# A change to a kernel

A Trainium2 kernel in raw Bass. Each change is traced through the code before it is run; then its result is given, and at the end why.

## The kernel

This version passes the check below. Parts that the changes do not touch are left out, as marked.

~~~python
import concourse.bass as bass
from concourse import mybir
from contextlib import ExitStack
def early_fusion_kernel(nc: bass.Bass, patches, txt, convT, conv_bias, cls, pos, inT, dw_rows, dw_b, xpT, dtT, dt_b,
                        a_logs, d_skip, outT, router_w, router_b, w1, w2, w3, out):
    f32, bf16, u32, i32 = mybir.dt.float32, mybir.dt.bfloat16, mybir.dt.uint32, mybir.dt.int32
    ALU, ACT, AX = mybir.AluOpType, mybir.ActivationFunctionType, mybir.AxisListType
    B = patches.shape[0]
    KC = patches.shape[2]
    NPOS = patches.shape[3]
    NTXT = txt.shape[1]
    D = txt.shape[2]
    DH = D // 2
    L = NPOS + NTXT
    J = outT.shape[1]
    NS = a_logs.shape[2]
    RANK = (dtT.shape[0] - 64) if dtT.shape[0] > 64 else dtT.shape[0]
    E = router_w.shape[2]
    HID = w1.shape[3]
    HC = HID // 128
    T = B * L
    EPS = 1e-5
    ROWS = [(NPOS + 1) // 2, NPOS // 2, NTXT]
    OFF = [0, ROWS[0], NPOS]
    R0 = ROWS[0]
    NT = 3 * B
    NX = ((T + 127) // 128 * 128 - E) // 128 + E
    NH = NT // 2
    h0_d = nc.dram_tensor("h0", (B, R0, 3 * D), f32, kind="Internal").ap()
    xh_d = nc.dram_tensor("rows", (T + 128, 2 * D), f32, kind="Internal").ap()
    bc_d = nc.dram_tensor("bc_rows", (2, 4 * NS, L), f32, kind="Internal").ap()
    top = ExitStack()
    with top:
        def sem(name):
            return top.enter_context(nc.semaphore(name))
        def sb(stack, name, shape, dt=f32):
            return stack.enter_context(nc.sbuf_tensor(name, shape, dt))
        def ps(stack, name, shape):
            return stack.enter_context(nc.psum_tensor(name, shape, f32))
        ident = sb(top, "ident", [128, 128])
        zero_s = sb(top, "zero_s", [128, D])
        lg = sb(top, "lg", [128, NT, E])
        tri = sb(top, "tri", [128, 128])
        ones = sb(top, "ones", [128, 128])
        cols = sb(top, "cols", [128, 128])
        tok1 = sb(top, "tok1", [128, NT])
        dummy1 = sb(top, "dummy1", [128, 1])
        outside = sb(top, "outside", [128, 3])
        prio = sb(top, "prio", [128, E])
        start_f = sb(top, "start_f", [1, NX])
        rb_s = sb(top, "rb_s", [128, E])
        xh = [sb(top, f"xh{p}", [R0, 3, 2 * D]) for p in range(2)]
# ... lines 53 to 83 left out
        UN = 2 * NS
        LP = L + 1
        POOL_N = [n for n in range(NS - 2) if n % 3 == 1]
        NP = len(POOL_N)
        ND = NS - NP
        RING = 4
        RINGP = 2
        HALVES = [(0, 512), (512, J * L)]
        SLOTS = 8
        AHEAD = 4
# ... lines 94 to 116 left out
        s3 = ExitStack()
# ... lines 118 to 122 left out
        best = sb(s3, "best", [128, NT])
        prob = sb(s3, "prob", [128, NT])
        onehot = sb(s3, "onehot", [128, NT, E])
        place = sb(s3, "place", [128, NT, E])
        cnt = sb(s3, "cnt", [128, E, NT + 1])
        keep = sb(s3, "keep", [128, E, NT + 1])
        cum = sb(s3, "cum", [128, E, NT + 1])
# ... lines 130 to 134 left out
        row_f = sb(s3, "row_f", [128, NT])
        tile_f = sb(s3, "tile_f", [128, NT])
        texp = sb(s3, "texp", [1, NX])
        texp_i = sb(s3, "texp_i", [1, NX], i32)
        RQ = 8
        pick_row = [sb(s3, f"pick_row{n}", [128, 128]) for n in range(RQ)]
        pick_tile = [sb(s3, f"pick_tile{n}", [128, 2, NX]) for n in range(RQ)]
        empty = sb(s3, "empty", [128, NX])
        idx_f = sb(s3, "idx_f", [128, NX])
        idx_u = sb(s3, "idx_u", [128, NX], u32)
        prob_s = sb(s3, "prob_s", [128, NX])
        NXS = 6
        NOS = 3
        xs = [sb(s3, f"xs{n}", [128, 2 * D]) for n in range(NXS)]
        xsT = [sb(s3, f"xsT{p}", [DH, 2, 128]) for p in range(2)]
        g1 = [sb(s3, f"g1_{p}", [128, HID]) for p in range(2)]
        act_s = [sb(s3, f"act_s{p}", [128, HID]) for p in range(2)]
        actT = [sb(s3, f"actT{p}", [128, HC, 128]) for p in range(2)]
        ys = [sb(s3, f"ys{p}", [128, D], bf16) for p in range(2)]
        o_s = [sb(s3, f"o_s{n}", [128, D]) for n in range(NOS)]
# ... lines 155 to 161 left out
        rank_ps, cnt_ps, inv_ps = up_ps[:, 0, :, :], up_ps[:, 1, :, :], dn_ps
# ... lines 163 to 197 left out
        xh_out = [sem(f"xh_out{p}") for p in range(2)]
        consts = sem("consts")
        pad_out = sem("pad_out")
        ln2 = sem("ln2")
        wr_in = sem("wr_in")
        route = sem("route")
        mark_ok = sem("mark_ok")
        rexp = sem("rexp")
        rank_ok = sem("rank_ok")
        row_ok = sem("row_ok")
        tile_ok = sem("tile_ok")
        inv_ok = sem("inv_ok")
        idx_ok = sem("idx_ok")
        xs_in = [sem(f"xs_in{n}") for n in range(NXS)]
        xsT_ps = sem("xsT_ps")
# ... lines 213 to 223 left out
        W2_DMAS = 11
        W3_DMAS = 3
        SET2 = 14
        CONSTS = 12
        ROUTE_HOT = 7
        ROUTE_SLOT = 27
        block = top.enter_context(nc.Block())
        USES = [(1, "x", 0, 0), (2, "x", 1, 0), (3, "x", 2, 0), (7, "o", 0, 0), (7, "o", 1, 0), (9, "e", 0, 0),
                (10, "e", 1, 0), (12, "s", 0, 0), (13, "o", 2, 0), (15, "dt", 0, 0), (16, "bc", 0, 0),
# ... lines 233 to 235 left out
        def nth(kind, j):
            return [(u[1], u[2], u[3]) for u in USES].index((kind, j, 0))
        X_LAST, O_LAST, S_LAST, E_LAST = nth("x", 2), nth("o", 2), nth("s", 1), nth("e", 1)
        BC, Z_LAST, T_LAST = nth("bc", 0), nth("z", 2), nth("t", 1)
        AHEAD_OF = {"s": -2, "l": -2, "o": -1, "z": 0, "x": 1, "dt": 1, "bc": 1, "p": 1, "e": 2, "t": 2}
        SG_AT, SILU_AT, GATE_AT, DELTA0_AT, DELTA1_AT = (5, 6, 8, 10), 11, 0, 24, 0
        SOFT_AT = {20: (0, 0), 21: (0, 1), 30: (1, 0), 31: (1, 1)}
        LN_AT = {13: (0, 3), 14: (3, 4), 15: (4, 6), 16: (6, 7), 18: (7, 11), 24: (11, 13)}
        LN_OPS = 13
        LN2_AT = {14: (0, 1), 16: (1, 2), 22: (2, 3), 23: (3, 5), 26: (5, 6), 27: (6, 7), 29: (7, 8), 31: (8, 12)}
        LN2_OPS = 12
        def first_uses(b):
            return [u[1:] for u in USES if u[1] in ("e", "t")] if b is not None else []
        NO = 3
        FRONT = [u[1:] for u in USES if AHEAD_OF[u[1]] == 1]
        BEFORE = [(0, u) for u in first_uses(0)] + [(0, u) for u in FRONT] + [(1, u) for u in first_uses(1)]
        AFTER = [(B - 2, ("s", 0, 0)), (B - 2, ("s", 1, 0)), (B - 2, ("l", 0, 0)), (B - 1, ("o", 0, 0)), (B - 1, ("o", 1, 0)),
                 (B - 1, ("o", 2, 0)), (B - 1, ("s", 0, 0)), (B - 1, ("s", 1, 0)), (B - 1, ("l", 0, 0))]
        def active(i, kind):
            return 0 <= i + AHEAD_OF[kind] < B
        def number(i, n):
            if not isinstance(i, int):
                return number(2, 0) - 2 * len(USES) + len(USES) * i + n
            held = sum(active(b, u[1]) for b in range(i) for u in USES)
            return len(BEFORE) + held + sum(active(i, u[1]) for u in USES[:n] if i < B)
        def bank(i, n, par):
            return number(i if isinstance(i, int) else 4 + par, n) % 2
        def uses_at(i, unit):
            return [(n, kind, j, k) for n, (a, kind, j, k) in enumerate(USES)
                    if a == unit and (not isinstance(i, int) or active(i, kind))]
        def before_number(b, kind, j):
            return [(a, u[0], u[1]) for a, u in BEFORE].index((b, kind, j))
        def is_first(i):
            return isinstance(i, int) and i == 0
        def is_last(i):
            return isinstance(i, int) and i == B - 1
        def has(i, kind):
            return not isinstance(i, int) or active(i, kind)
        def on_pool(u):
            return u % NS in POOL_N
        def on_dve(u):
            return not on_pool(u)
        def dve_units(i, u):
            return 2 * ND * i + sum(1 for v in range(u) if not on_pool(v))
        def pool_units(i, u):
            return 2 * NP * i + sum(1 for v in range(u) if on_pool(v))
        def unit_at(i, u):
            return (i + u // UN, u % UN)
        def is_unit(i, u):
            i, u = unit_at(i, u)
            return not isinstance(i, int) or 0 <= i < B
        def all_batches(eng, body):
            body(0, 0, 0)
            body(1, 1, 0)
            with eng.Fori(1, (B - 4) // 2) as g:
                body(2 * g, 0, g)
                body(2 * g + 1, 1, g)
            for i in range(B - 4, B):
                body(i, i % 2, i // 2)
        @block.sync
        def _(sp):
            def load_xt(b):
                sp.dma_start(xt[:, :, :], patches[b]).then_inc(xt_in, 16)
            def load_txt(b):
                sp.dma_start(h0[0:NTXT, 2, :], txt[b]).then_inc(txt_in, 16)
            sp.dma_start(convT_s[:, :, :], convT).then_inc(w1_in, 16)
            load_xt(0)
            sp.dma_start(posb[:, 0, :], pos[0:R0]).then_inc(w1_in, 16)
            sp.dma_start(posb[0:ROWS[1], 1, :], pos[R0:NPOS]).then_inc(w1_in, 16)
            sp.dma_start(emb_bias[1:R0, 0, :], conv_bias[0:R0 - 1]).then_inc(w1_in, 16)
            sp.dma_start(emb_bias[0:1, 0, :], cls).then_inc(w1_in, 16)
            sp.dma_start(emb_bias[0:ROWS[1], 1, :], conv_bias[0:ROWS[1]]).then_inc(w1_in, 16)
            sp.wait_ge(clear1, 2)
            load_txt(0)
# ... lines 310 to 314 left out
            def store_h0(b):
                sp.wait_ge(ln1, LN_OPS * b + 2)
                sp.dma_start(h0_d[b], h0[:, :, :].rearrange("r t d -> r (t d)")).then_inc(h0_out, 16)
            def next_txt(b):
                sp.wait_ge(ln1, LN_OPS * b)
                load_txt(b)
            def fill_pads():
                sp.wait_ge(consts, 1)
                for a in range(2):
                    sp.dma_start(xh_d[T:T + 128, D * a:D * a + D], zero_s[:, :]).then_inc(pad_out, 16)
                sp.dma_start(rb_s[:, :], router_b).then_inc(wr_in, 16)
            def load_res(i, p):
                sp.dma_start(xh[p][:, :, D:2 * D], h0_d[i].rearrange("r (t d) -> r t d", t=3)).then_inc(hres_in[p], 16)
            def store_xh(b, p):
                sp.wait_ge(ln2, LN2_OPS * b + LN2_OPS)
                for t in range(3):
                    sp.dma_start(xh_d[bass.ds(L * b + OFF[t], ROWS[t]), :], xh[p][0:ROWS[t], t, :]).then_inc(xh_out[p], 16)
            def store_bc(b, p, count):
                sp.wait_ge(misc_free, count)
                sp.dma_start(bc_d[p], bc_sb[:, :]).then_inc(bc_out, 16)
            def load_bc(i, k, p):
                j, n = (i, 0) if k == 1 else (i - 1, NS)
                if not is_first(i):
                    sp.wait_ge(dbu_ok, UN * j + n)
                if k == 0:
                    sp.wait_ge(bc_out, 16 * i + 16)
                sp.dma_start(b_all[k][:, :, :], bc_d[p, 2 * NS * k:2 * NS * k + NS].unsqueeze(0)
                             .to_broadcast([128, NS, L])).then_inc(b_in[k], 16)
                if not is_first(i):
                    sp.wait_ge(hc_free, dve_units(j, n) + 1)
                sp.dma_start(c_all[k][:, :, :], bc_d[p, 2 * NS * k + NS:2 * NS * k + 2 * NS].unsqueeze(0)
                             .to_broadcast([128, NS, L])).then_inc(c_in[k], 16)
            def body(i, p, g):
                load_bc(i, 1, p)
                if has(i, "s"):
                    store_xh(i - 2, p)
                    sp.wait_ge(xh_out[p], 48 * g)
                sp.wait_ge(h0_out, 16 * i + 16)
                load_res(i, p)
# ... lines 354 to 381 left out
            sp.wait_ge(scan_ok, UN * B)
            sp.dma_start(w3_s, w3).then_inc(w3_in, 16)
            store_xh(B - 1, 1)
        @block.gpsimd
        def _(gp):
            gp.memset(zero_s[:, :], 0.0).then_inc(consts, 1)
            gp.memset(ident[:, :], 0.0).then_inc(gp_set, 1)
            gp.memset(ones[:, :], 1.0).then_inc(gp_set, 1)
            gp.memset(outside[:, :], 0.0).then_inc(gp_set, 1)
            gp.wait_ge(gp_set, 3)
            gp.affine_select(out=ident[:, :], in_=ident[:, :], compare_op=ALU.not_equal, fill=1.0, base=0,
                             pattern=[[-1, 128]], channel_multiplier=1).then_inc(gp_set, 1)
            gp.affine_select(out=tri[:, :], in_=ones[:, :], compare_op=ALU.is_gt, fill=0.0, base=0,
                             pattern=[[1, 128]], channel_multiplier=-1).then_inc(consts, 1)
            for t in range(3):
                gp.affine_select(out=outside[:, t:t + 1], in_=outside[:, t:t + 1], compare_op=ALU.is_gt, fill=1000.0,
                                 base=ROWS[t], pattern=[[0, 1]], channel_multiplier=-1).then_inc(consts, 1)
                gp.iota(tok1[:, t:NT:3], pattern=[[L, B]], base=OFF[t] + 1, channel_multiplier=1,
                        allow_small_or_imprecise_dtypes=True).then_inc(consts, 1)
            gp.iota(start_f[:, :], pattern=[[128, NX]], base=0, channel_multiplier=0,
                    allow_small_or_imprecise_dtypes=True).then_inc(consts, 1)
            gp.iota(prio[:, :], pattern=[[-1, E]], base=E, channel_multiplier=0,
                    allow_small_or_imprecise_dtypes=True).then_inc(consts, 1)
            gp.iota(cols[:, :], pattern=[[1, 128]], base=0, channel_multiplier=0,
                    allow_small_or_imprecise_dtypes=True).then_inc(consts, 1)
            gp.iota(dummy1[:, :], pattern=[[1, 1]], base=T + 1, channel_multiplier=1,
                    allow_small_or_imprecise_dtypes=True).then_inc(consts, 1)
            gp.wait_ge(set2, SET2)
            gp.memset(dbu_s[:, :, :, 0:1], 0.0).then_inc(pads, 1)
            def delta_du(i, k):
                gp.wait_ge(sp_ln, 2 * i + k + 1)
                if not is_first(i):
                    gp.wait_ge(da_ok, UN * (i - 1) + NS * k + NS)
                gp.tensor_tensor(delta[:, k, :, :], relx[:, :, :], absx[:, :, :], ALU.add).then_inc(delta_ok, 1)
                gp.wait_ge(delta_ok, 2 * i + k + 1)
                gp.wait_ge(u_ok, i + 1)
                if not is_first(i):
                    gp.wait_ge(dbu_ok, UN * (i - 1) + NS * k + NS)
                gp.tensor_tensor(du[:, k, :, :], delta[:, k, :, :], u_s[:, :, :], ALU.mult).then_inc(du_ok, 1)
            def times_sigmoid(i):
                gp.wait_ge(sg_ok, i + 1)
                if not is_first(i):
                    gp.wait_ge(skip_ok, i)
                    gp.wait_ge(du_ok, 2 * i)
                gp.tensor_tensor(u_s[:, :, :], relx[:, :, :], absx[:, :, :], ALU.mult).then_inc(u_ok, 1)
            def times_b(i, u):
                k, n = u // NS, u % NS
# ... lines 429 to 443 left out
            def times_c(i, u):
                k, n = u // NS, u % NS
                if n == POOL_N[0]:
                    gp.wait_ge(c_in[k], 16 * i + 16)
                gp.wait_ge(scan_ok, UN * i + u + 1)
                m = pool_units(0, u)
                if not (is_first(i) and m < RINGP):
                    gp.wait_ge(hp_free, pool_units(i, u) - RINGP + 1)
                gp.tensor_tensor(hp[:, m % RINGP, :].rearrange("p (j t) -> p j t", j=J), dbu_s[:, u % SLOTS, :, 1:LP],
                                 c_all[k][:, n:n + 1, :].to_broadcast([128, J, L]), ALU.mult).then_inc(hp_full, 1)
            def body(i, p, g):
                for u in range(UN):
                    if u == DELTA1_AT:
                        delta_du(i, 1)
                    if u == SILU_AT and not is_last(i):
                        times_sigmoid(i + 1)
                    if u == DELTA0_AT and not is_last(i):
                        delta_du(i + 1, 0)
                    if u % 2 == 0 and is_unit(i, u + AHEAD):
                        times_b(*unit_at(i, u + AHEAD))
                    if u and on_pool(u - 1):
                        times_c(i, u - 1)
# ... lines 466 to 475 left out
            gp.memset(keep[:, :, 0:1], 0.0).then_inc(mark_ok, 1)
            gp.wait_ge(consts, CONSTS - 1)
            gp.wait_ge(route, ROUTE_SLOT)
            for c in range(NT):
                if c >= RQ:
                    gp.wait_ge(inv_ok, c - RQ + 1)
                gp.tensor_scalar(pick_row[c % RQ][:, :], cols[:, :], row_f[:, c:c + 1], None, ALU.is_equal)\
                  .then_inc(row_ok, 1)
            def gather(t):
                if t >= NXS:
                    gp.wait_ge(o_ok, t - NXS + 1)
                gp.indirect_dma_start(xs[t % NXS][:, :], None, xh_d,
                                      bass.IndirectOffsetOnAxis(ap=idx_u[:, t:t + 1], axis=0)).then_inc(xs_in[t % NXS], 16)
            def scatter(t):
                gp.wait_ge(o_ok, t + 1)
                if t > 0:
                    gp.wait_ge(o_out[(t - 1) % NOS], 16 * ((t - 1) // NOS) + 16)
                gp.indirect_dma_start(out, bass.IndirectOffsetOnAxis(ap=idx_u[:, t:t + 1], axis=0),
                                      o_s[t % NOS][:, :], None).then_inc(o_out[t % NOS], 16)
            gp.wait_ge(idx_ok, 3)
            for p in range(2):
                gp.wait_ge(xh_out[p], 48 * (B // 2))
            gp.wait_ge(pad_out, 32)
            for t in range(3):
                gather(t)
            for t in range(NX + 2):
# ... lines 502 to 505 left out
            for n in range(NOS):
                gp.wait_ge(o_out[n], 16 * len(range(n, NX, NOS)))
        @block.scalar
        def _(act):
            act.preload_act_table_set("natural_log_exp_and_others")
            act.wait_ge(clear1, 6)
            def take(count, bk, kind, j, k, b, p):
                act.wait_ge(misc_full, count + 1)
                m = misc[:, bk, :]
                if kind == "x":
                    if j == 0 and not is_first(b):
                        act.wait_ge(delta_ok, 2 * b)
                    act.activation(relx[:, j, :], m[:, 0:L], ACT.Identity, bias=dwb[:, j:j + 1]).then_inc(misc_free, 1)
                elif kind == "o":
                    act.activation(xh[p][0:ROWS[j], j, D:2 * D], m[0:ROWS[j], 0:D], ACT.Copy,
                                   accum_out=lst2[0:ROWS[j], 0, j:j + 1]).then_inc(misc_free, 1)
                elif kind == "s":
                    act.activation(x2T[:, j, :], m[0:DH, 0:L], ACT.Copy).then_inc(misc_free, 1)
# ... lines 524 to 585 left out
            def norm2(b, p, a, z, o_last):
                c = LN2_OPS * b
                mean, rstd, shift = lst2[:, 1, :], lst2[:, 4, :], lst2[:, 5, :]
                for op in range(a, z):
                    if op == 0:
                        act.wait_ge(misc_free, o_last + 1)
                        act.activation(mean, lst2[:, 0, :], ACT.Copy, scale=-1.0 / D).then_inc(ln2, 1)
                    elif op < 4:
                        t = op - 1
                        act.wait_ge(ln2, c + 1)
                        act.activation(junk[0:ROWS[t], t, :], xh[p][0:ROWS[t], t, D:2 * D], ACT.Square,
                                       bias=mean[0:ROWS[t], t:t + 1], accum_out=lst2[0:ROWS[t], 2, t:t + 1]).then_inc(ln2, 1)
                    elif op == 4:
                        act.wait_ge(ln2, c + 4)
                        act.activation(lst2[:, 3, :], lst2[:, 2, :], ACT.Ln, scale=1.0 / D, bias=c_eps[:, :]).then_inc(ln2, 1)
                    elif op == 5:
                        act.wait_ge(ln2, c + 5)
                        act.activation(rstd, lst2[:, 3, :], ACT.Exp, scale=-0.5).then_inc(ln2, 1)
                    elif op < 9:
                        t = op - 6
                        act.wait_ge(ln2, c + 6)
                        act.activation(shift[:, t:t + 1], mean[:, t:t + 1], ACT.Copy, scale=rstd[:, t:t + 1]).then_inc(ln2, 1)
                    else:
                        t = op - 9
                        act.wait_ge(ln2, c + 9)
                        act.activation(xh[p][0:ROWS[t], t, 0:D], xh[p][0:ROWS[t], t, D:2 * D], ACT.Identity,
                                       scale=rstd[0:ROWS[t], t:t + 1], bias=shift[0:ROWS[t], t:t + 1]).then_inc(ln2, 1)
            def soft(nxt, k, step):
                c = 4 * (2 * nxt + k)
                if step == 0:
                    act.wait_ge(sp_exp, c + 3)
                    act.activation(absx[:, :, :], absx[:, :, :], ACT.Exp, scale=-1.0).then_inc(sp_exp, 1)
                else:
                    act.wait_ge(sp_exp, c + 4)
                    act.activation(absx[:, :, :], absx[:, :, :], ACT.Ln, bias=1.0).then_inc(sp_ln, 1)
# ... lines 621 to 680 left out
            for n, (b, (kind, j, k)) in enumerate(AFTER):
                c = number(B, 0) + n
                take(c, c % 2, kind, j, k, b, b % 2)
                if kind == "o" and j == 2:
                    norm2(b, b % 2, 0, LN2_OPS, c)
            act.wait_ge(route, 4)
            act.activation(lt[:, :, :], lt[:, :, :], ACT.Exp).then_inc(rexp, 1)
            def xsT_copy(t):
                act.wait_ge(xsT_ps, t + 1)
                if t >= 2:
                    act.wait_ge(up_ok, t - 1)
                act.activation(xsT[t % 2][:, :, :], tr3[0:DH, t % 2, 0:256].rearrange("p (a b) -> p a b", a=2),
                               ACT.Copy).then_inc(xsT_ok, 1)
# ... lines 694 to 710 left out
        def _(pe):
# ... lines 712 to 777 left out
            def sums_after(u):
                return [v for v in (u - 1, u - 3) if 0 <= v < UN and on_pool(v) == (v == u - 3)]
            LATE = [v for u in range(UN, UN + 3) for v in sums_after(u)]
# ... lines 781 to 793 left out
            def skip(i):
                if not is_first(i):
                    pe.wait_ge(gated, i)
                for j in range(J):
                    for n, (a, b) in enumerate(HALVES):
                        a, b = max(a, L * j), min(b, L * j + L)
                        if a < b:
                            mm = pe.matmul(y_ps[:, a:b], diag_d[:, j, :], u_s[:, j, a - L * j:b - L * j],
                                           start=(j == 0 or a == 512), stop=False)
                mm.then_inc(skip_ok, 1)
# ... lines 804 to 825 left out
            for n, (b, (kind, j, k)) in enumerate(AFTER):
                c = number(B, 0) + n
                put(c, c % 2, kind, j, k, b, b % 2, b // 2, 0, c)
            pe.wait_ge(route, ROUTE_HOT)
            pe.wait_ge(misc_free, number(B, 0) + len(AFTER))
            for ops, out_ps in ((tri, rank_ps), (ones, cnt_ps)):
                for n in range(2):
                    mm = pe.matmul(out_ps[:, n, 0:NH * E], ops[:, :],
                                   onehot[:, NH * n:NH * n + NH, :].rearrange("p t e -> p (t e)"), start=True, stop=True)
                mm.then_inc(rank_ok, 1)
            for c in range(NT):
                pe.wait_ge(row_ok, c + 1)
                pe.wait_ge(tile_ok, c + 1)
                pe.matmul(inv_ps[:, 0:2 * NX], pick_row[c % RQ][:, :],
                          pick_tile[c % RQ][:, :, :].rearrange("p a t -> p (a t)"),
                          start=(c == 0), stop=(c == NT - 1)).then_inc(inv_ok, 1)
            def expert_of(t):
                return pe.value_load(texp_i[0:1, t:t + 1], min_val=0, max_val=E - 1)
            def transpose_x(t):
                pe.wait_ge(xs_in[t % NXS], 16 * (t // NXS) + 16)
                if t >= 2:
                    pe.wait_ge(xsT_ok, t - 1)
                for h in range(2):
                    mm = pe.transpose(tr3[0:DH, t % 2, 128 * h:128 * h + 128], xs[t % NXS][:, DH * h:DH * h + DH],
                                      ident[:, :])
                mm.then_inc(xsT_ps, 1)
            pe.wait_ge(w3_in, 16 * W3_DMAS)
            pe.wait_ge(idx_ok, 4)
# ... lines 854 to 888 left out
        def _(dve):
# ... lines 890 to 914 left out
            def gate(i, p):
                dve.wait_ge(hc_free, dve_units(i, UN))
                dve.wait_ge(hp_free, pool_units(i, UN))
                dve.wait_ge(misc_free, number(i, Z_LAST) + 1)
                dve.tensor_tensor(yg[:, :, :], y_ps[:, 0:J * L].rearrange("p (j t) -> p j t", j=J), z_s[:, :, :], ALU.mult).then_inc(gated, 1)
            def scan(i, u):
                k = u // NS
                dve.wait_ge(dbu_ok, UN * i + u + 1)
                dve.wait_ge(da_ok, UN * i + u + 1)
                a = da_ps[:, u % 2, 0:J * LP]
                b = dbu_s[:, u % SLOTS, :, :].rearrange("p j t -> p (j t)")
                o = b if on_pool(u) else a
                if k == 1:
                    a, b, o = a[:, ::-1], b[:, ::-1], o[:, ::-1]
                dve.tensor_tensor_scan(o, a, b, 0.0, ALU.mult, ALU.add).then_inc(scan_ok, 1)
            def times_c(i, u, p):
                k, n = u // NS, u % NS
                if n == 0:
                    dve.wait_ge(c_in[k], 16 * i + 16)
                m = dve_units(0, u)
                if not (is_first(i) and m < RING):
                    dve.wait_ge(hc_free, dve_units(i, u) - RING + 1)
                dve.wait_ge(scan_ok, UN * i + u + 1)
                h = da_ps[:, u % 2, 0:J * LP].rearrange("p (j t) -> p j t", j=J)[:, :, 1:LP]
                dve.tensor_tensor(hc[:, (m + 2 * ND * p) % RING, :].rearrange("p (j t) -> p j t", j=J), h, c_all[k][:, n:n + 1, :].to_broadcast([128, J, L]), ALU.mult)\
                   .then_inc(hc_full, 1)
            def body(i, p, g):
                for u in range(UN):
                    scan(i, u)
                    if not on_pool(u):
                        times_c(i, u, p)
                    if u == GATE_AT and not is_first(i):
                        gate(i - 1, 1 - p)
# ... lines 948 to 951 left out
            def step(ins):
                ins.then_inc(route, 1)
                done[0] += 1
                dve.wait_ge(route, done[0])
            def over_e(x):
                return x.unsqueeze(2).to_broadcast([128, NT, E])
            dve.wait_ge(misc_free, number(B, 0) + len(AFTER))
            dve.wait_ge(wr_in, 16)
            dve.wait_ge(consts, CONSTS)
            step(dve.tensor_tensor(lg[:, :, :], lg[:, :, :], rb_s[:, :].unsqueeze(1).to_broadcast([128, NT, E]), ALU.add))
            step(dve.tensor_reduce(lmax[:, :], lg[:, :, :], AX.X, ALU.max))
# ... lines 963 to 965 left out
            step(dve.tensor_reduce(best[:, :], onehot[:, :, :], AX.X, ALU.max))
            step(dve.tensor_tensor(best[:, :].rearrange("p (b t) -> p b t", t=3), best[:, :].rearrange("p (b t) -> p b t", t=3),
                                   outside[:, :].unsqueeze(1).to_broadcast([128, B, 3]), ALU.add))
            step(dve.tensor_tensor(onehot[:, :, :], onehot[:, :, :], over_e(best[:, :]), ALU.is_equal))
            assert done[0] == ROUTE_HOT
            dve.wait_ge(rexp, 1)
            step(dve.tensor_reduce(lmax[:, :], lt[:, :, :], AX.X, ALU.add))
            step(dve.reciprocal(prob[:, :], lmax[:, :]))
            dve.wait_ge(mark_ok, 3)
            dve.wait_ge(rank_ok, 2)
            for n in range(2):
                step(dve.tensor_copy(cnt[:, :, 1 + NH * n:1 + NH * n + NH],
# ... lines 978 to 986 left out
                step(dve.tensor_tensor(place[:, NH * n:NH * n + NH, :], rank_ps[:, n, 0:NH * E].rearrange("p (t e) -> p t e", e=E),
                                       cum[:, :, NH * n:NH * n + NH].rearrange("p e t -> p t e"), ALU.add))
            step(dve.tensor_tensor(place[:, :, :], place[:, :, :], ends[:, 0:E].unsqueeze(1).to_broadcast([128, NT, E]), ALU.add))
            step(dve.tensor_tensor(place[:, :, :], place[:, :, :], onehot[:, :, :], ALU.mult))
            step(dve.tensor_reduce(slot_f[:, :], place[:, :, :], AX.X, ALU.add))
            step(dve.tensor_copy(slot_i[:, 0, :], slot_f[:, :]))
            step(dve.tensor_scalar(slot_i[:, 1, :], slot_i[:, 0, :], 127, None, ALU.bitwise_and))
            step(dve.tensor_scalar(slot_i[:, 2, :], slot_i[:, 0, :], 7, None, ALU.logical_shift_right))
            step(dve.tensor_copy(tile_f[:, :], slot_i[:, 2, :]))
            step(dve.tensor_tensor(row_f[:, :].rearrange("p (b t) -> p b t", t=3), slot_i[:, 1, :].rearrange("p (b t) -> p b t", t=3),
                                   outside[:, :].unsqueeze(1).to_broadcast([128, B, 3]), ALU.add))
            assert done[0] == ROUTE_SLOT, (done[0], ROUTE_SLOT)
            for c in range(NT):
                if c >= RQ:
                    dve.wait_ge(inv_ok, c - RQ + 1)
                dve.tensor_scalar(pick_tile[c % RQ][:, 0, :], cols[:, 0:NX], tile_f[:, c:c + 1], tok1[:, c:c + 1],
                                  ALU.is_equal, ALU.mult)
                dve.tensor_scalar(pick_tile[c % RQ][:, 1, :], cols[:, 0:NX], tile_f[:, c:c + 1], prob[:, c:c + 1],
                                  ALU.is_equal, ALU.mult).then_inc(tile_ok, 1)
            step(dve.memset(texp[:, :], 0.0))
            for e in range(1, E):
                step(dve.scalar_tensor_tensor(texp[:, :], start_f[:, :], ends[0:1, e:e + 1], texp[:, :],
                                              ALU.is_ge, ALU.add))
            dve.wait_ge(inv_ok, NT)
            step(dve.tensor_scalar(empty[:, :], inv_ps[:, 0:NX], 0.0, dummy1[:, :], ALU.is_equal, ALU.mult))
            step(dve.scalar_tensor_tensor(idx_f[:, :], inv_ps[:, 0:NX], -1.0, empty[:, :], ALU.add, ALU.add))
            dve.tensor_copy(idx_u[:, :], idx_f[:, :]).then_inc(idx_ok, 3)
            dve.tensor_copy(prob_s[:, :], inv_ps[:, NX:2 * NX]).then_inc(route, 1)
            dve.tensor_copy(texp_i[:, :], texp[:, :]).then_inc(idx_ok, 1)
            for t in range(NX + 2):
                if t < NX:
                    dve.wait_ge(g1_ok, t + 1)
                    if t >= 2:
                        dve.wait_ge(actT_ps, t - 1)
                    dve.tensor_tensor(act_s[t % 2][:, :], g1[t % 2][:, :], up_ps[:, t % 2, 1, :], ALU.mult).then_inc(act_ok, 1)
                if t >= 2:
                    v = t - 2
                    dve.wait_ge(dn_ok, v + 1)
                    dve.tensor_copy(ys[v % 2][:, :], dn_ps[:, 0:D]).then_inc(ys_ok, 1)
                    dve.wait_ge(ys_ok, v + 1)
                    if v == 0:
                        dve.wait_ge(route, done[0] + 1)
                    if v >= NOS:
                        dve.wait_ge(o_out[v % NOS], 16 * (v // NOS))
                    dve.wait_ge(xs_in[v % NXS], 16 * (v // NXS) + 16)
                    dve.scalar_tensor_tensor(o_s[v % NOS][:, :], ys[v % 2][:, :], prob_s[:, v:v + 1],
                                             xs[v % NXS][:, D:2 * D], ALU.mult, ALU.add).then_inc(o_ok, 1)
_INS = ["patches", "txt", "convT", "conv_bias", "cls", "pos", "inT", "dw_rows", "dw_b", "xpT", "dtT", "dt_b", "a_logs",
        "d_skip", "outT", "router_w", "router_b", "w1", "w2", "w3"]
def kernel(x, txt, L0_tok_conv_w, L0_tok_conv_b, L0_tok_cls_token, L0_tok_pos_emb, L0_attn_in_proj_w, L0_attn_conv_w,
# ... lines 1037 to 1041 left out
    B, C, H, W = x.shape
    D, _, P, _ = L0_tok_conv_w.shape
    n = H // P
    DH, J = D // 2, L0_attn_out_proj_w.shape[1] // 128
    R = L0_attn_dt_proj_w.shape[2]
    S = L0_attn_A_logs.shape[1]
    E, _, HID = L0_ffn_w1.shape
# ... lines 1049 to 1053 left out
    rows = [xw[k, R:] for k in range(2)] + [xw[0, :R], np.zeros((64 - R, xw.shape[2]), f), xw[1, :R]]
# ... lines 1055 to 1057 left out
    def by_block(a, *rest):
        return np.asarray(a).reshape(-1, 128, *rest).transpose(1, 0, *range(2, 2 + len(rest)))
# ... lines 1060 to 1083 left out
    for name in _INS:
        a = np.ascontiguousarray(arrays[name])
        feeds[f"in_{name}"] = a
        args.append(nc.dram_tensor(f"in_{name}", a.shape, mybir.dt.from_np(a.dtype), kind="ExternalInput").ap())
    L = n * n + 1 + txt.shape[1]
    out = nc.dram_tensor("out", (B * L + 128, D), mybir.dt.float32, kind="ExternalOutput").ap()
# ... lines 1090 to 1093 left out
~~~

## The check

Each version is built for the chip and then run in the instruction-level simulator with its race detector on. The run must end, and the outputs must be finite and agree with the reference within bounds. A version can fail by a data race, a semaphore race, a deadlock, NaN or inf, wrong values, a read of memory that it has not written, or a refusal by the build. The simulator fills memory that was never written with NaN and refuses most reads of bytes that still belong to an earlier tile. The race detector takes semaphore waits and drains, with what follows from them, as order. Queue order serves between TensorE's matmuls and transposes, except in the row-tile case below; on another engine it does not order a compute instruction's write after an earlier compute instruction's read, whatever the distance. It also counts as data races, when nothing orders them, two engines on one PSUM bank and 32-partition quadrant, reads included; two matmuls from different row tiles of one tiling mode into one bank and quadrant; and two Pool instructions in which different Q7 cores both read or both write the same 16 partitions, the cores being counted from each operand's start partition. A wait on an engine's compute instruction covers its earlier compute instructions. Most reads of SBUF or PSUM bytes last written under another tensor's name are refused, padding included.

## Change 1, to the kernel above

~~~diff
--- before.py
+++ after.py
@@ -27,7 +27,8 @@
     NX = ((T + 127) // 128 * 128 - E) // 128 + E
     NH = NT // 2
     h0_d = nc.dram_tensor("h0", (B, R0, 3 * D), f32, kind="Internal").ap()
-    xh_d = nc.dram_tensor("rows", (T + 128, 2 * D), f32, kind="Internal").ap()
+    W = 2 * D + 4
+    xh_d = nc.dram_tensor("rows", (T + 128, W), f32, kind="Internal").ap()
     bc_d = nc.dram_tensor("bc_rows", (2, 4 * NS, L), f32, kind="Internal").ap()
     top = ExitStack()
     with top:
@@ -40,10 +41,11 @@
         ident = sb(top, "ident", [128, 128])
         zero_s = sb(top, "zero_s", [128, D])
         lg = sb(top, "lg", [128, NT, E])
-        tri = sb(top, "tri", [128, 128])
+        tri = sb(top, "tri", [128, 128], bf16)
         ones = sb(top, "ones", [128, 128])
         cols = sb(top, "cols", [128, 128])
-        tok1 = sb(top, "tok1", [128, NT])
+        ones_b = sb(top, "ones_b", [128, 128], bf16)
+        tok = sb(top, "tok", [128, NT, 2])
         dummy1 = sb(top, "dummy1", [128, 1])
         outside = sb(top, "outside", [128, 3])
         prio = sb(top, "prio", [128, E])
@@ -123,6 +125,7 @@
         best = sb(s3, "best", [128, NT])
         prob = sb(s3, "prob", [128, NT])
         onehot = sb(s3, "onehot", [128, NT, E])
+        chosen = sb(s3, "chosen", [128, NT, E], bf16)
         place = sb(s3, "place", [128, NT, E])
         cnt = sb(s3, "cnt", [128, E, NT + 1])
         keep = sb(s3, "keep", [128, E, NT + 1])
@@ -136,16 +139,17 @@
         tile_f = sb(s3, "tile_f", [128, NT])
         texp = sb(s3, "texp", [1, NX])
         texp_i = sb(s3, "texp_i", [1, NX], i32)
-        RQ = 8
-        pick_row = [sb(s3, f"pick_row{n}", [128, 128]) for n in range(RQ)]
-        pick_tile = [sb(s3, f"pick_tile{n}", [128, 2, NX]) for n in range(RQ)]
+        GT = 8
+        NG = NT // GT
+        is_tile = [sb(s3, f"is_tile{n}", [128, GT, NX], bf16) for n in range(2)]
+        pick_row = [sb(s3, f"pick_row{n}", [128, GT, 128], bf16) for n in range(2)]
+        pick_tile = [sb(s3, f"pick_tile{n}", [128, GT, 2, NX], bf16) for n in range(2)]
         empty = sb(s3, "empty", [128, NX])
         idx_f = sb(s3, "idx_f", [128, NX])
         idx_u = sb(s3, "idx_u", [128, NX], u32)
-        prob_s = sb(s3, "prob_s", [128, NX])
         NXS = 6
         NOS = 3
-        xs = [sb(s3, f"xs{n}", [128, 2 * D]) for n in range(NXS)]
+        xs = [sb(s3, f"xs{n}", [128, W]) for n in range(NXS)]
         xsT = [sb(s3, f"xsT{p}", [DH, 2, 128]) for p in range(2)]
         g1 = [sb(s3, f"g1_{p}", [128, HID]) for p in range(2)]
         act_s = [sb(s3, f"act_s{p}", [128, HID]) for p in range(2)]
@@ -206,6 +210,8 @@
         rank_ok = sem("rank_ok")
         row_ok = sem("row_ok")
         tile_ok = sem("tile_ok")
+        same_ok = sem("same_ok")
+        prob_out = sem("prob_out")
         inv_ok = sem("inv_ok")
         idx_ok = sem("idx_ok")
         xs_in = [sem(f"xs_in{n}") for n in range(NXS)]
@@ -224,8 +230,9 @@
         W2_DMAS = 11
         W3_DMAS = 3
         SET2 = 14
-        CONSTS = 12
+        CONSTS = 16
         ROUTE_HOT = 7
+        ROUTE_PROB = 9
         ROUTE_SLOT = 27
         block = top.enter_context(nc.Block())
         USES = [(1, "x", 0, 0), (2, "x", 1, 0), (3, "x", 2, 0), (7, "o", 0, 0), (7, "o", 1, 0), (9, "e", 0, 0),
@@ -320,15 +327,15 @@
                 load_txt(b)
             def fill_pads():
                 sp.wait_ge(consts, 1)
-                for a in range(2):
-                    sp.dma_start(xh_d[T:T + 128, D * a:D * a + D], zero_s[:, :]).then_inc(pad_out, 16)
+                for a, w in ((0, D), (D, D), (2 * D, W - 2 * D)):
+                    sp.dma_start(xh_d[T:T + 128, a:a + w], zero_s[:, 0:w]).then_inc(pad_out, 16)
                 sp.dma_start(rb_s[:, :], router_b).then_inc(wr_in, 16)
             def load_res(i, p):
                 sp.dma_start(xh[p][:, :, D:2 * D], h0_d[i].rearrange("r (t d) -> r t d", t=3)).then_inc(hres_in[p], 16)
             def store_xh(b, p):
                 sp.wait_ge(ln2, LN2_OPS * b + LN2_OPS)
                 for t in range(3):
-                    sp.dma_start(xh_d[bass.ds(L * b + OFF[t], ROWS[t]), :], xh[p][0:ROWS[t], t, :]).then_inc(xh_out[p], 16)
+                    sp.dma_start(xh_d[bass.ds(L * b + OFF[t], ROWS[t]), 0:2 * D], xh[p][0:ROWS[t], t, :]).then_inc(xh_out[p], 16)
             def store_bc(b, p, count):
                 sp.wait_ge(misc_free, count)
                 sp.dma_start(bc_d[p], bc_sb[:, :]).then_inc(bc_out, 16)
@@ -382,6 +389,10 @@
             sp.wait_ge(scan_ok, UN * B)
             sp.dma_start(w3_s, w3).then_inc(w3_in, 16)
             store_xh(B - 1, 1)
+            sp.wait_ge(route, ROUTE_PROB)
+            for t in range(3):
+                sp.dma_start(xh_d[0:T, 2 * D:2 * D + 1].rearrange("(b l) o -> l b o", l=L)[OFF[t]:OFF[t] + ROWS[t], :, :],
+                             prob[0:ROWS[t], t:NT:3].unsqueeze(2), allow_slow_non_contiguous=True).then_inc(prob_out, 16)
         @block.gpsimd
         def _(gp):
             gp.memset(zero_s[:, :], 0.0).then_inc(consts, 1)
@@ -391,12 +402,16 @@
             gp.wait_ge(gp_set, 3)
             gp.affine_select(out=ident[:, :], in_=ident[:, :], compare_op=ALU.not_equal, fill=1.0, base=0,
                              pattern=[[-1, 128]], channel_multiplier=1).then_inc(gp_set, 1)
-            gp.affine_select(out=tri[:, :], in_=ones[:, :], compare_op=ALU.is_gt, fill=0.0, base=0,
+            gp.tensor_copy(ones_b[:, :], ones[:, :]).then_inc(consts, 1)
+            gp.wait_ge(consts, 2)
+            gp.affine_select(out=tri[:, :], in_=ones_b[:, :], compare_op=ALU.is_gt, fill=0.0, base=0,
                              pattern=[[1, 128]], channel_multiplier=-1).then_inc(consts, 1)
             for t in range(3):
                 gp.affine_select(out=outside[:, t:t + 1], in_=outside[:, t:t + 1], compare_op=ALU.is_gt, fill=1000.0,
                                  base=ROWS[t], pattern=[[0, 1]], channel_multiplier=-1).then_inc(consts, 1)
-                gp.iota(tok1[:, t:NT:3], pattern=[[L, B]], base=OFF[t] + 1, channel_multiplier=1,
+                gp.iota(tok[:, t:NT:3, 0], pattern=[[1, B]], base=1, channel_multiplier=0,
+                        allow_small_or_imprecise_dtypes=True).then_inc(consts, 1)
+                gp.iota(tok[:, t:NT:3, 1], pattern=[[0, B]], base=OFF[t] - L // 2, channel_multiplier=1,
                         allow_small_or_imprecise_dtypes=True).then_inc(consts, 1)
             gp.iota(start_f[:, :], pattern=[[128, NX]], base=0, channel_multiplier=0,
                     allow_small_or_imprecise_dtypes=True).then_inc(consts, 1)
@@ -404,7 +419,7 @@
                     allow_small_or_imprecise_dtypes=True).then_inc(consts, 1)
             gp.iota(cols[:, :], pattern=[[1, 128]], base=0, channel_multiplier=0,
                     allow_small_or_imprecise_dtypes=True).then_inc(consts, 1)
-            gp.iota(dummy1[:, :], pattern=[[1, 1]], base=T + 1, channel_multiplier=1,
+            gp.iota(dummy1[:, :], pattern=[[1, 1]], base=T + L - L // 2, channel_multiplier=1,
                     allow_small_or_imprecise_dtypes=True).then_inc(consts, 1)
             gp.wait_ge(set2, SET2)
             gp.memset(dbu_s[:, :, :, 0:1], 0.0).then_inc(pads, 1)
@@ -476,11 +491,12 @@
             gp.memset(keep[:, :, 0:1], 0.0).then_inc(mark_ok, 1)
             gp.wait_ge(consts, CONSTS - 1)
             gp.wait_ge(route, ROUTE_SLOT)
-            for c in range(NT):
-                if c >= RQ:
-                    gp.wait_ge(inv_ok, c - RQ + 1)
-                gp.tensor_scalar(pick_row[c % RQ][:, :], cols[:, :], row_f[:, c:c + 1], None, ALU.is_equal)\
-                  .then_inc(row_ok, 1)
+            for g in range(NG):
+                c = GT * g
+                if g >= 2:
+                    gp.wait_ge(inv_ok, g - 1)
+                gp.tensor_tensor(pick_row[g % 2][:, :, :], cols[:, :].unsqueeze(1).to_broadcast([128, GT, 128]),
+                                 row_f[:, c:c + GT].unsqueeze(2).to_broadcast([128, GT, 128]), ALU.is_equal).then_inc(row_ok, 1)
             def gather(t):
                 if t >= NXS:
                     gp.wait_ge(o_ok, t - NXS + 1)
@@ -495,7 +511,8 @@
             gp.wait_ge(idx_ok, 3)
             for p in range(2):
                 gp.wait_ge(xh_out[p], 48 * (B // 2))
-            gp.wait_ge(pad_out, 32)
+            gp.wait_ge(pad_out, 48)
+            gp.wait_ge(prob_out, 48)
             for t in range(3):
                 gather(t)
             for t in range(NX + 2):
@@ -828,17 +845,19 @@
                 put(c, c % 2, kind, j, k, b, b % 2, b // 2, 0, c)
             pe.wait_ge(route, ROUTE_HOT)
             pe.wait_ge(misc_free, number(B, 0) + len(AFTER))
-            for ops, out_ps in ((tri, rank_ps), (ones, cnt_ps)):
+            for ops, out_ps in ((tri, rank_ps), (ones_b, cnt_ps)):
                 for n in range(2):
                     mm = pe.matmul(out_ps[:, n, 0:NH * E], ops[:, :],
-                                   onehot[:, NH * n:NH * n + NH, :].rearrange("p t e -> p (t e)"), start=True, stop=True)
+                                   chosen[:, NH * n:NH * n + NH, :].rearrange("p t e -> p (t e)"), start=True, stop=True)
                 mm.then_inc(rank_ok, 1)
-            for c in range(NT):
-                pe.wait_ge(row_ok, c + 1)
-                pe.wait_ge(tile_ok, c + 1)
-                pe.matmul(inv_ps[:, 0:2 * NX], pick_row[c % RQ][:, :],
-                          pick_tile[c % RQ][:, :, :].rearrange("p a t -> p (a t)"),
-                          start=(c == 0), stop=(c == NT - 1)).then_inc(inv_ok, 1)
+            for g in range(NG):
+                pe.wait_ge(row_ok, g + 1)
+                pe.wait_ge(tile_ok, g + 1)
+                for c in range(GT):
+                    mm = pe.matmul(inv_ps[:, 0:2 * NX], pick_row[g % 2][:, c, :],
+                                   pick_tile[g % 2][:, c, :, :].rearrange("p a t -> p (a t)"),
+                                   start=(g == 0 and c == 0), stop=(g == NG - 1 and c == GT - 1))
+                mm.then_inc(inv_ok, 1)
             def expert_of(t):
                 return pe.value_load(texp_i[0:1, t:t + 1], min_val=0, max_val=E - 1)
             def transpose_x(t):
@@ -966,11 +985,12 @@
             step(dve.tensor_reduce(best[:, :], onehot[:, :, :], AX.X, ALU.max))
             step(dve.tensor_tensor(best[:, :].rearrange("p (b t) -> p b t", t=3), best[:, :].rearrange("p (b t) -> p b t", t=3),
                                    outside[:, :].unsqueeze(1).to_broadcast([128, B, 3]), ALU.add))
-            step(dve.tensor_tensor(onehot[:, :, :], onehot[:, :, :], over_e(best[:, :]), ALU.is_equal))
+            step(dve.tensor_tensor(chosen[:, :, :], onehot[:, :, :], over_e(best[:, :]), ALU.is_equal))
             assert done[0] == ROUTE_HOT
             dve.wait_ge(rexp, 1)
             step(dve.tensor_reduce(lmax[:, :], lt[:, :, :], AX.X, ALU.add))
             step(dve.reciprocal(prob[:, :], lmax[:, :]))
+            assert done[0] == ROUTE_PROB
             dve.wait_ge(mark_ok, 3)
             dve.wait_ge(rank_ok, 2)
             for n in range(2):
@@ -987,7 +1007,7 @@
                 step(dve.tensor_tensor(place[:, NH * n:NH * n + NH, :], rank_ps[:, n, 0:NH * E].rearrange("p (t e) -> p t e", e=E),
                                        cum[:, :, NH * n:NH * n + NH].rearrange("p e t -> p t e"), ALU.add))
             step(dve.tensor_tensor(place[:, :, :], place[:, :, :], ends[:, 0:E].unsqueeze(1).to_broadcast([128, NT, E]), ALU.add))
-            step(dve.tensor_tensor(place[:, :, :], place[:, :, :], onehot[:, :, :], ALU.mult))
+            step(dve.tensor_tensor(place[:, :, :], place[:, :, :], chosen[:, :, :], ALU.mult))
             step(dve.tensor_reduce(slot_f[:, :], place[:, :, :], AX.X, ALU.add))
             step(dve.tensor_copy(slot_i[:, 0, :], slot_f[:, :]))
             step(dve.tensor_scalar(slot_i[:, 1, :], slot_i[:, 0, :], 127, None, ALU.bitwise_and))
@@ -996,22 +1016,24 @@
             step(dve.tensor_tensor(row_f[:, :].rearrange("p (b t) -> p b t", t=3), slot_i[:, 1, :].rearrange("p (b t) -> p b t", t=3),
                                    outside[:, :].unsqueeze(1).to_broadcast([128, B, 3]), ALU.add))
             assert done[0] == ROUTE_SLOT, (done[0], ROUTE_SLOT)
-            for c in range(NT):
-                if c >= RQ:
-                    dve.wait_ge(inv_ok, c - RQ + 1)
-                dve.tensor_scalar(pick_tile[c % RQ][:, 0, :], cols[:, 0:NX], tile_f[:, c:c + 1], tok1[:, c:c + 1],
-                                  ALU.is_equal, ALU.mult)
-                dve.tensor_scalar(pick_tile[c % RQ][:, 1, :], cols[:, 0:NX], tile_f[:, c:c + 1], prob[:, c:c + 1],
-                                  ALU.is_equal, ALU.mult).then_inc(tile_ok, 1)
+            for g in range(NG):
+                c = GT * g
+                if g >= 2:
+                    dve.wait_ge(inv_ok, g - 1)
+                dve.tensor_tensor(is_tile[g % 2][:, :, :], cols[:, 0:NX].unsqueeze(1).to_broadcast([128, GT, NX]),
+                                  tile_f[:, c:c + GT].unsqueeze(2).to_broadcast([128, GT, NX]), ALU.is_equal).then_inc(same_ok, 1)
+                dve.wait_ge(same_ok, g + 1)
+                dve.tensor_tensor(pick_tile[g % 2][:, :, :, :], is_tile[g % 2][:, :, :].unsqueeze(2).to_broadcast([128, GT, 2, NX]),
+                                  tok[:, c:c + GT, :].unsqueeze(3).to_broadcast([128, GT, 2, NX]), ALU.mult).then_inc(tile_ok, 1)
             step(dve.memset(texp[:, :], 0.0))
             for e in range(1, E):
                 step(dve.scalar_tensor_tensor(texp[:, :], start_f[:, :], ends[0:1, e:e + 1], texp[:, :],
                                               ALU.is_ge, ALU.add))
-            dve.wait_ge(inv_ok, NT)
+            dve.wait_ge(inv_ok, NG)
             step(dve.tensor_scalar(empty[:, :], inv_ps[:, 0:NX], 0.0, dummy1[:, :], ALU.is_equal, ALU.mult))
-            step(dve.scalar_tensor_tensor(idx_f[:, :], inv_ps[:, 0:NX], -1.0, empty[:, :], ALU.add, ALU.add))
+            step(dve.scalar_tensor_tensor(empty[:, :], empty[:, :], float(L // 2 - L), inv_ps[:, NX:2 * NX], ALU.add, ALU.add))
+            step(dve.scalar_tensor_tensor(idx_f[:, :], inv_ps[:, 0:NX], float(L), empty[:, :], ALU.mult, ALU.add))
             dve.tensor_copy(idx_u[:, :], idx_f[:, :]).then_inc(idx_ok, 3)
-            dve.tensor_copy(prob_s[:, :], inv_ps[:, NX:2 * NX]).then_inc(route, 1)
             dve.tensor_copy(texp_i[:, :], texp[:, :]).then_inc(idx_ok, 1)
             for t in range(NX + 2):
                 if t < NX:
@@ -1024,12 +1046,10 @@
                     dve.wait_ge(dn_ok, v + 1)
                     dve.tensor_copy(ys[v % 2][:, :], dn_ps[:, 0:D]).then_inc(ys_ok, 1)
                     dve.wait_ge(ys_ok, v + 1)
-                    if v == 0:
-                        dve.wait_ge(route, done[0] + 1)
                     if v >= NOS:
                         dve.wait_ge(o_out[v % NOS], 16 * (v // NOS))
                     dve.wait_ge(xs_in[v % NXS], 16 * (v // NXS) + 16)
-                    dve.scalar_tensor_tensor(o_s[v % NOS][:, :], ys[v % 2][:, :], prob_s[:, v:v + 1],
+                    dve.scalar_tensor_tensor(o_s[v % NOS][:, :], ys[v % 2][:, :], xs[v % NXS][:, 2 * D:2 * D + 1],
                                              xs[v % NXS][:, D:2 * D], ALU.mult, ALU.add).then_inc(o_ok, 1)
 _INS = ["patches", "txt", "convT", "conv_bias", "cls", "pos", "inT", "dw_rows", "dw_b", "xpT", "dtT", "dt_b", "a_logs",
         "d_skip", "outT", "router_w", "router_b", "w1", "w2", "w3"]
~~~

### Trace

1. The diff, in order.
- `W = 2 * D + 4`; DRAM tensor `rows` (`xh_d`) grows from 2D to 2D+4 columns.
- `tri` becomes bf16, `ones_b` is new in bf16, and `tok [128, NT, 2]` replaces `tok1`.
- `chosen` is new (bf16). `GT = 8`, `NG = NT // GT`; `is_tile`, `pick_row`, `pick_tile` become pairs of grouped bf16 buffers; `prob_s` is removed; `xs` is W wide.
- Semaphores `same_ok` and `prob_out` are new; `CONSTS = 16`, `ROUTE_PROB = 9`.
- SP: three pad DMAs, `store_xh` restricted to `0:2 * D`, three DMAs of `prob` into column 2D.
- Pool: `ones_b` copy, two iotas per `t`, new `dummy1` base, grouped `pick_row`, waits on `pad_out` 48 and `prob_out` 48.
- PE: rank and count matmuls on bf16, inverse matmuls in groups of 8, one `inv_ok` per group.
- DVE: `chosen`, grouped `is_tile`/`pick_tile`, three-step index, scale read from `xs[..][:, 2 * D:2 * D + 1]`.

2. Does `CONSTS` still match? Increments now: `zero_s` 1, `ones_b` 2, `tri` 3, three trips of `outside` plus two iotas to 12, `start_f` 13, `prio` 14, `cols` 15, `dummy1` 16. Pool waits for 15, which covers `cols`; DVE waits for 16, which covers `dummy1`. `gp.wait_ge(consts, 2)` covers the `ones_b` copy before `tri` reads it. SP's `wait_ge(consts, 1)` is met by the `zero_s` memset, the first instruction in Pool's order. The counts agree.

3. Are bf16 values exact? `tri`, `ones_b`, `chosen`, `is_tile`, `pick_row` hold 0 or 1. `tok[..., 0]` is b+1, from 1 to B. `tok[..., 1]` is OFF[t]+p−L//2, which for real tokens lies within about half of L on either side of 0. With three tiles of at most 128 rows, L is at most 384, so the magnitude is at most 192, below 256. Larger values can occur only on partitions past ROWS[t], where `row_f` has 1000 added, so `pick_row` is 0 there; the values are finite. The products are exact and PSUM accumulates in fp32.

4. Is the index right? A filled slot has first column b+1 and second column OFF+p−L//2, with `empty` 0. Step two gives `empty` = (L//2−L)+OFF+p−L//2 = OFF+p−L. Step three gives L(b+1)+OFF+p−L = Lb+OFF+p, the row that `store_xh` writes. An empty slot has both columns 0: `empty` = T+L−L//2+q, then T+q after the constant, then T+q. That is a pad row, unique per partition as before. The integers stay exact in fp32.

5. Group ring. g=0 and g=1 need no wait; g=2 waits `inv_ok` 1, the last g waits NG−2. `inv_ok` g−1 comes from the final matmul of group g−2, and TensorE completes matmuls in program order. That group waited for `row_ok` and `tile_ok` g−1, so `pick_row[g % 2]` and `pick_tile[g % 2]` are free. Can the new `is_tile[g % 2]` write overtake DVE's own read at g−2? `tile_ok` g−1 is the completion of that read, and DVE sees it through `inv_ok`. The read after the write is closed by `dve.wait_ge(same_ok, g + 1)`. First `start` is at g=0,c=0 and last `stop` at the final pair, so one accumulation group stays open in that region, as before.

6. Does NG·GT cover NT? NT = 3B, so B must be a multiple of 8. The value of B is not printed. If it were not a multiple, the last tiles would be lost; the printed lines cannot decide that.

7. Operands. `pick_tile` is [128, GT, 2, NX]: a partition dimension plus three free dimensions, with zero steps only on inputs. That fits a three-pattern layout with three free dimensions. Pool's `tensor_tensor` reads SBUF only. Each matmul pairs bf16 with bf16 and writes fp32 PSUM. `place` times `chosen` mixes dtypes, which the engine converts to fp32. Lines 978 to 986 are left out, so another use of `onehot` there is not visible.

8. Route counts. `chosen` is step 7, the sum is 8, `reciprocal` is 9 and matches `ROUTE_PROB`. SP waits for 9 after `store_xh(B - 1, 1)`. Step 9 needs `rexp`, `misc_free`, `wr_in` and `consts`, none of which comes after that wait on SP, so no cycle shows. The extra `route` increment went with `prob_s` and with the `v == 0` wait. The new scale in `xs` is covered by `dve.wait_ge(xs_in[v % NXS], ...)`. PSUM `inv_ps` is last read by the `idx_f` step, before `idx_ok` 4 lets PE reuse the bank.

9. Prob DMAs. Destination is rows Lb+OFF[t]+p, column 2D only; source is `prob[0:ROWS[t], t:NT:3]`, shapes [ROWS, B, 1] on both sides. Three DMAs give 48 on `prob_out`, and Pool waits for all 48, so the full count means all landed. `store_xh` writes 0:2D, disjoint columns. No DRAM write race is visible.

10. Space. `pick_row` is 4096 bytes before and after, `pick_tile` 64·NX before and after, `is_tile` adds 32·NX, `prob_s` returns 4·NX, `xs` adds 96 bytes, `chosen` 2·NT·E. The growth is small and the total cannot be formed. The s3 overlay of earlier memory is in left-out lines.

11. Who writes every byte of a gathered row? Gather is `gp.indirect_dma_start(xs[t % NXS][:, :], None, xh_d, ...)` with `xs` W wide, so each index fetches columns 0 to 2D+3. Pad rows T to T+127: the list `((0, D), (D, D), (2 * D, W - 2 * D))` writes all W. Token rows 0 to T−1: `store_xh` writes 0:2D and the prob DMA writes `2 * D:2 * D + 1`. Columns 2D+1, 2D+2, 2D+3 have no writer. `rows` is `kind="Internal"`, with no host input behind it, and its only other printed writers are those above. Left-out SP lines 354 to 381 could hold another, but the diff touches none there.

12. Do the three columns reach a result? The transpose reads `xs` columns within 0:D, the final operation reads D:2D and column 2D. So the NaN in columns 2D+1 to 2D+3 never enters `o_s`, and the output values would be right. The read itself still happens in gather 0, whose filled slots point at token rows: 12 bytes per row of DRAM never written. The earlier version had no such read, since both halves of every row were stored.

13. Weighing. Counts, index arithmetic, ring waits and semaphores close. One fault remains, certain on every schedule if DMA sources are held to the rule: the gather copies never-written DRAM words. A version fails by reading memory it has not written, and this occurs before any output. The doubt is whether a plain DMA copy of unused NaN filler is caught; if not, the version would pass. The forecast is a read of unwritten memory at the first gather.

Verdict before the run: it reads memory that it has not written, or goes out of bounds (chance of passing: 42 in 100).

### Result

The version was refused by the build.

~~~text
AssertionError: tensor_tensor on nc.gpsimd: is_equal with in0 dt.float32, in1 dt.float32 and out dt.bfloat16 has no Pool-engine datapath: with a floating-point out the Pool engine runs only pow, or add, subtract and mult on floating-point inputs (neuron-cc: NCC_IBIR766 "the Pool engine only supports pow/add/subtract/mult for float TensorTensor", or NCC_IXCG966 / NCC_IXCG083 when in0 is a 32- or 64-bit integer); use nc.vector.tensor_tensor
  line 1110, in kernel: early_fusion_kernel(nc, *args, out)
  line 396, in early_fusion_kernel: @block.gpsimd
  line 498, in _: gp.tensor_tensor(pick_row[g % 2][:, :, :], cols[:, :].unsqueeze(1).to_broadcast([128, GT, 128]),
~~~

## Trying a fix

The message says that Pool has no datapath for `is_equal` with two fp32 inputs and a bf16 output: with a floating-point out, its `tensor_tensor` runs only pow, add, subtract and mult. The change set this off where it replaced Pool's per-tile `tensor_scalar` by `gp.tensor_tensor(pick_row[g % 2][:, :, :], ...)`; step 7 checked only memory and missed the operation. No other printed Pool `tensor_tensor` compares. The repair tried here forms the grouped bf16 comparison on an engine that has it. Vector suits: it already forms `is_tile` this way, sees `row_f` through `route`, `cols` through `consts`, and both buffers' release through `inv_ok`. Separately, steps 11 and 12 show that gathers fetch three columns of token rows without a printed writer; `W = 2 * D + 1` removes them, and the one-column pad store then takes the slow-pattern permission that the `prob` stores have.

~~~diff
--- before.py
+++ after.py
@@ -28,5 +28,5 @@
     NH = NT // 2
     h0_d = nc.dram_tensor("h0", (B, R0, 3 * D), f32, kind="Internal").ap()
-    W = 2 * D + 4
+    W = 2 * D + 1
     xh_d = nc.dram_tensor("rows", (T + 128, W), f32, kind="Internal").ap()
     bc_d = nc.dram_tensor("bc_rows", (2, 4 * NS, L), f32, kind="Internal").ap()
@@ -329,5 +329,6 @@
                 sp.wait_ge(consts, 1)
                 for a, w in ((0, D), (D, D), (2 * D, W - 2 * D)):
-                    sp.dma_start(xh_d[T:T + 128, a:a + w], zero_s[:, 0:w]).then_inc(pad_out, 16)
+                    sp.dma_start(xh_d[T:T + 128, a:a + w], zero_s[:, 0:w],
+                                 allow_slow_non_contiguous=True).then_inc(pad_out, 16)
                 sp.dma_start(rb_s[:, :], router_b).then_inc(wr_in, 16)
             def load_res(i, p):
@@ -492,10 +493,4 @@
             gp.wait_ge(consts, CONSTS - 1)
             gp.wait_ge(route, ROUTE_SLOT)
-            for g in range(NG):
-                c = GT * g
-                if g >= 2:
-                    gp.wait_ge(inv_ok, g - 1)
-                gp.tensor_tensor(pick_row[g % 2][:, :, :], cols[:, :].unsqueeze(1).to_broadcast([128, GT, 128]),
-                                 row_f[:, c:c + GT].unsqueeze(2).to_broadcast([128, GT, 128]), ALU.is_equal).then_inc(row_ok, 1)
             def gather(t):
                 if t >= NXS:
@@ -1021,4 +1016,6 @@
                 if g >= 2:
                     dve.wait_ge(inv_ok, g - 1)
+                dve.tensor_tensor(pick_row[g % 2][:, :, :], cols[:, :].unsqueeze(1).to_broadcast([128, GT, 128]),
+                                  row_f[:, c:c + GT].unsqueeze(2).to_broadcast([128, GT, 128]), ALU.is_equal).then_inc(row_ok, 1)
                 dve.tensor_tensor(is_tile[g % 2][:, :, :], cols[:, 0:NX].unsqueeze(1).to_broadcast([128, GT, NX]),
                                   tile_f[:, c:c + GT].unsqueeze(2).to_broadcast([128, GT, NX]), ALU.is_equal).then_inc(same_ok, 1)
~~~

The comparison now has the form of the `is_tile` instruction on Vector, and `row_ok` still rises once per group, before `tile_ok`, so no wait cycle arises. `pick_row` is reused only after `inv_ok` g-1. With `W = 2 * D + 1`, every gathered column is stored, and `pad_out` still reaches 48. Risks are the odd row length in the gather, the patterns of the `prob` stores, and faults in later lines that the refused build never reached. Chance of passing: 76 in 100.

The patched version passed the check.

The run confirms that the build accepts the grouped bf16 comparison on Vector and that the patched version passes the check; it was not run on a chip. The patch cures the refusal. It gives up Pool's share of the work. The `W` and pad-store hunks were not run alone, so neither the need for them nor a refusal of the unwritten columns is proven.

## Why change 1 failed

The rule that decides the case comes from the build's message: on Pool, the ALU operation and the input and output dtypes together decide whether a `tensor_tensor` can run, and a comparison that gives a floating-point result is not among those it can. Before the change the comparison was a `gp.tensor_scalar` per tile, a different instruction, which built with a float32 output; grouping eight tiles turned it into the two-tensor form.

On a chip. The build refuses this version, so no program exists and nothing reaches a chip.

The trace in hindsight. Step 7 went wrong. It closed the Pool instruction with "Pool's `tensor_tensor` reads SBUF only", which tests the memory but not the operation or the dtypes, although the code prints both. Step 13 then wrote "One fault remains" and forecast a read of unwritten memory; the run ended at the build instead, on the Pool instruction.

Step 11 was right on the code: columns `2 * D + 1` to `2 * D + 3` of the token rows have no printed writer, while `gather` fetches all W. The build stopped first, so whether that read would be refused is not shown by a run. The patched version has `W = 2 * D + 1`, where the gap is gone.

Step 10 gave correct figures but an incomplete list. The old eight `pick_tile` buffers took 8 · 2 · NX · 4 = 64·NX bytes, and the new pair takes 2 · 8 · 2 · NX · 2 = 64·NX. `pick_row` was 8 · 128 · 4 = 4096 and is 2 · 8 · 128 · 2 = 4096 too. Those sums stand, while `ones_b` (256 bytes), the smaller `tri` and the doubled `tok` were not counted.

To carry over. When a change adds a Pool `tensor_tensor`, or turns another Pool instruction into one, check the ALU operation together with the input and output dtypes: as the message states, with a floating-point output only pow, or add, subtract and mult on floating-point inputs, can run there, so a comparison such as `is_equal` is refused.
